# A change to a kernel

A Trainium2 kernel in raw Bass. Each change is traced through the code before it is run; then its result is given, and at the end why.

## The inputs

From the reference program:

~~~python
kernel_name = 'mk_conv_preact_d2_conv_nchw192_cf5e6d'
~~~

The reference program's inputs, by name, type and shape:

~~~text
x: float32 [16, 192, 56, 56]
L0_conv_Wk: float32 [192, 192]
L0_conv_Wv: float32 [192, 192]
L0_conv_Wr: float32 [192, 192]
L0_conv_Wo: float32 [192, 192]
L0_conv_ln_g: float32 [192]
L0_conv_ln_b: float32 [192]
L0_conv_w_decay: float32 [192]
L0_conv_u: float32 [192]
L1_conv_g1: float32 [192]
L1_conv_b1: float32 [192]
L1_conv_g2: float32 [192]
L1_conv_b2: float32 [192]
L1_conv_W_in_x: float32 [384, 192]
L1_conv_W_in_z: float32 [384, 192]
L1_conv_conv_w_f: float32 [384, 4]
L1_conv_conv_b_f: float32 [384]
L1_conv_W_xproj_f: float32 [44, 384]
L1_conv_W_dt_f: float32 [384, 12]
L1_conv_dt_bias_f: float32 [384]
L1_conv_A_log_f: float32 [384, 16]
L1_conv_D_f: float32 [384]
L1_conv_conv_w_b: float32 [384, 4]
L1_conv_conv_b_b: float32 [384]
L1_conv_W_xproj_b: float32 [44, 384]
L1_conv_W_dt_b: float32 [384, 12]
L1_conv_dt_bias_b: float32 [384]
L1_conv_A_log_b: float32 [384, 16]
L1_conv_D_b: float32 [384]
L1_conv_W_out: float32 [192, 384]
L1_conv_b_out: float32 [192]
~~~

## The kernel

This version passes the check below. Parts that the changes do not touch are left out, as marked.

~~~python
from contextlib import ExitStack
import concourse.bass as bass
from concourse import mybir
F32 = mybir.dt.float32
ALU = mybir.AluOpType
ACT = mybir.ActivationFunctionType
B, C, L = 16, 192, 3136
CP, CJ = 96, 2
T, NC = 448, 7
EJ = 3
NS = 16
R = 12
CLAMP = 30.0
NI = 2 * NC
NP = NS // 2
PER = EJ * NP
Q = NI * PER
CHUNK = [(0, c) for c in range(NC)] + [(1, c) for c in reversed(range(NC))]
T1 = T + 1
# ... lines 20 to 22 left out
for _q in range(Q):
    NV.append(NV[-1] + ON_VECTOR[_q // NP % EJ][_q % NP])
AHEAD, LAG = 2, 2
NB, NH, NPR = 3, 3, 4
NXC, NDT, NDU, NR2 = 5, 3, 3, 3
DECAY, DUBANK, YBANK, WBANK = (0, 2), 4, 5, (6, 7)
class Waits:
    def __init__(self, e):
        self.e, self.at = e, {}
    def wait_ge(self, sem, value):
        if value > self.at.get(sem.num, 0):
            self.e.wait_ge(sem, value)
            self.at[sem.num] = value
def ch(c):
    return slice(c * T, (c + 1) * T)
def rev(ap, s):
    return ap[:, ::-1] if s else ap
def side_schedule():
    pe, act, dve, pool, sp = [], [], [], [], []
    def conv(i, e, t):
        if (i, e) == (0, 0):
            dve.append((t, "cd", i, e))
        else:
            pe.append((t, "cv", i, e))
        act.extend([(t + 1.9, "c1", i, e), (t + 2.6, "c2", i, e), (t + 3.2, "c3", i, e), (t + 3.9, "c4", i, e)])
        dve.append((t + 4.6, "xc", i, e))
    def step_size(i, e, t):
        pe.append((t, "t", i, e))
        act.extend([(t + 1, "t1", i, e), (t + 2, "t2", i, e), (t + 2.6, "t3", i, e)])
        dve.append((t + 2.9, "td", i, e))
        pool.append((t + 3.9, "du", i, e))
        pe.append((max(NP * (EJ * i + e) - 2, t + 4.5), "dp", i, e))
        o = max(t + 3.4, NP * (EJ * i + e - 2) - 0.5 if i else t)
        sp.extend([(o, "dd", i, e), (o + 0.02, "de", i, e), (t + 5 if i or e else o + 0.01, "ud", i, e)])
    def project(i, t, u, v):
        pe.append((t, "xp", i, 0))
        act.append((t + v, "p1", i, 0))
        sp.append((t + 1.5, "cw", i, 0))
        for e in range(EJ):
            step_size(i, e, t + u[e] if i or not e else (-1.9, 1)[e - 1])
        for G in range(4):
            r = PER * i - NP + 2 * G if i else -100
# ... lines 65 to 68 left out
    def gate(i, e, t):
        pe.append((t, "z", i, e))
        act.extend([(t + 2, "z1", i, e), (t + 2.7, "z2", i, e), (t + 3.3, "z3", i, e), (t + 4, "z4", i, e)])
        pool.append((t + 4.8, "g", i, e))
    for i in range(NI):
        s = CHUNK[i][0]
        t = PER * (i - 1) - 2.5 * (i > 1) if i else -60
        if not s:
# ... lines 77 to 85 left out
            for e, (u, v) in enumerate(((4.2, 6.4), (4.3, 8.6 if i > 1 else 7.4), (6.2, 11))):
                pe.append((t + u, "x", i, e))
                act.append((t + u + 1.2, "xe", i, e))
                conv(i, e, t + v)
            project(i, t + 15.6, (1.2, 1.7, 4.7), 1.2)
        else:
            sp += [(t - 8, "xl", i, 0), (t + 9, "nl", i, 0)]
            for e, v in enumerate((1.3, 6.0, 10.7)):
# ... lines 94 to 98 left out
            gate(i, 2, t + 33.4)
            for k in range(CJ):
                o = t + 2 * PER + (6.4, 7.9)[k]
                pe.append((o, "o", i, k))
                dve.append((o + 1.5, "ou", i, k))
            sp.append((o + 2.5, "out", i, 0))
            sp.append((t + PER + 4, "yl", i, 0))
        for e in range(EJ):
            t = NP * (EJ * i + e + 1) + LAG - 1
            if not s:
                act.append((t + 0.9, "ye", i, e))
            else:
                dve.append((t + 1.5, "ye", i, e))
        if not s:
# ... lines 113 to 123 stand in the diff
    read = {(name, i, e): t for p in plans[1:4] for t, name, i, e in p}
    release = {(name, i, e): read.get((last.get(name), i, e)) for _, name, i, e in plans[0]}
    for k, (t, name, i, e) in enumerate(a for a in plans[0] if a[1] not in ("dp", "gv", "gw", "gk", "oa")):
        banks = WBANK if t >= -10 else [*WBANK, 0, 1, 2, 3]
        b = banks[k % len(banks)] if t < -10 else min(banks, key=lambda n: until.get(n, -99))
        until[b] = release[name, i, e]
        jobs[name, i, e] = (k, b, used.get(b, 0))
        used[b] = used.get(b, 0) + 1
        if t < -10:
            first = dict(used)
    jobs["cv", 0, 0] = (None, DUBANK, 0)
    return plans, jobs, first
class Steps:
    def __init__(self, plan):
# ... lines 138 to 145 left out
def build(nc, d, ctx):
    def sb(name, shape, dt=F32):
        return ctx.enter_context(nc.sbuf_tensor(name, shape, dt))
    def sem(name):
        return ctx.enter_context(nc.semaphore(name))
# ... lines 151 to 175 left out
    gs = sb("gs", [CP, 6, CJ])
    st = sb("st", [CP, CJ, NC, 6])
    eps = sb("eps", [128, 1])
    x1 = sb("x1", [CP, CJ, L])
# ... lines 180 to 183 left out
    arena = sb("arena", [128, arena_n])
    ps = ctx.enter_context(nc.psum_tensor("ps", [128, 8, 512], F32))
    s_ld = [sem(f"x_loaded{c}") for c in range(NC)]
    s_last = sem("last_x_stored")
# ... lines 188 to 203 left out
    s_w = sem("weights_loaded")
    s_we = sem("weights_exp")
    s_wv = sem("weights_vec")
    s_wb = sem("weights_bias")
    s_ws, s_wm = sem("first_stats"), sem("first_mean")
    s_wz, s_wg, s_wd = sem("zero_set"), sem("taps_built"), sem("taps_stored")
    all_w = 16 * len(loads)
    class Norm:
        def __init__(self, ph, banks):
            self.v, self.t, self.a = sem(ph + "_stat_vec"), sem(ph + "_stat_sum"), sem(ph + "_stat_exp")
            self.pm, self.pv = (ps[0:CP, b, 0:CJ] for b in banks)
        def vector(self, e, w, base):
            w.wait_ge(self.t, 1)
            e.tensor_tensor(gs[:, 0, :], mv[:, :, 0], self.pm, ALU.subtract).then_inc(self.v, 1)
            w.wait_ge(self.v, base + 1)
            e.tensor_tensor(gs[:, 1, :], gs[:, 0, :], gs[:, 0, :], ALU.mult).then_inc(self.v, 1)
            w.wait_ge(self.v, base + 2)
            e.tensor_tensor(gs[:, 2, :], mv[:, :, 1], gs[:, 1, :], ALU.add).then_inc(self.v, 1)
            w.wait_ge(self.t, 2)
            e.tensor_scalar(gs[:, 3, :], self.pv, 1e-5, None, ALU.add, ALU.bypass).then_inc(self.v, 1)
            w.wait_ge(self.a, 2)
            e.scalar_tensor_tensor(gs[:, 5, :], self.pm, -1.0, gs[:, 4, :], ALU.mult, ALU.mult).then_inc(self.v, 1)
            return base + 5
        def tensor(self, e, w, base):
# ... lines 228 to 230 left out
            e.matmul(self.pv, grp[:, :], gs[:, 2, :], start=True, stop=True).then_inc(self.t, 1)
        def scalar(self, e, w, base):
            w.wait_ge(self.v, base + 4)
            e.activation(gs[:, 3, :], gs[:, 3, :], ACT.Ln).then_inc(self.a, 1)
            w.wait_ge(self.a, 1)
            e.activation(gs[:, 4, :], gs[:, 3, :], ACT.Exp, scale=-0.5).then_inc(self.a, 1)
    b_v0, b_t0, b_a0, b_ws, b_bm, b_bi, b_k = (sem("b_" + k) for k in (
        "stat_vec", "stat_sum", "stat_exp", "scaled", "bias_sum", "bias", "k"))
    KB = 4
    def chunk_of(c):
        return x1[:, :, ch(c)] if c else x0[:, :, :]
    def product(e, b, m, s, t):
        f, r = chunk_of(s), chunk_of(NC - 1 - s)
        o = C * m
        for i in range(CJ):
            last = dict(start=i == 0, stop=i == 1)
            if t == 0:
                k = e.matmul(ps[:, b, 0:T], ws[:, i, o:o + 128], f[:, i, :], **last)
            if t == 1:
                k = e.matmul(ps[:, b, 0:T], ws[:, i, o:o + 128], rev(r[:, i, :], 1), **last)
            if t == 2:
                e.matmul(ps[0:64, b, 0:T], ws[:, i, o + 128:o + C], f[:, i, :], **last)
                k = e.matmul(ps[64:128, b, 0:T], ws[:, i, o + 128:o + C], rev(r[:, i, :], 1), **last)
        return k
    class Before:
        def __init__(self, e, w):
            self.e, self.w = e, w
        def merge(self):
            for j in range(CJ):
                self.e.bn_aggr(mv[:, j, :], st[:, j, :, :].rearrange("p a b -> p (a b)")).then_inc(b_v0, 1)
# ... lines 261 to 263 left out
        def centre(self, b):
            self.e.tensor_tensor(gs[:, 0, :], mv[:, :, 0], ps[0:CP, b, 0:CJ], ALU.subtract).then_inc(b_v0, 1)
        def square(self):
            self.w.wait_ge(b_v0, 3)
            self.e.activation(gs[:, 1, :], gs[:, 0, :], ACT.Square).then_inc(b_a0, 1)
        def variance(self, b):
            self.w.wait_ge(b_a0, 1)
            self.e.matmul(ps[0:CP, b, CJ:2 * CJ], grp[:, :], mv[:, :, 1], start=True, stop=False)
            self.e.matmul(ps[0:CP, b, CJ:2 * CJ], grp[:, :], gs[:, 1, :], start=False, stop=True).then_inc(b_t0, 1)
        def root(self, b):
            e, w = self.e, self.w
            w.wait_ge(b_t0, 1)
            e.activation(gs[:, 3, :], ps[0:CP, b, CJ:2 * CJ], ACT.Ln, bias=eps[0:CP, :]).then_inc(b_a0, 1)
            w.wait_ge(b_a0, 2)
            e.activation(gs[:, 4, :], gs[:, 3, :], ACT.Exp, scale=-0.5).then_inc(b_a0, 1)
        def scaled(self):
            self.w.wait_ge(b_a0, 3)
            for i in range(CJ):
                self.e.activation(ws[:, i, :], w0[:, i, :], ACT.Copy, scale=gs[:, 4, i:i + 1]).then_inc(b_ws, 1)
        def shift(self, b):
            e, w = self.e, self.w
            w.wait_ge(b_a0, 3)
            e.scalar_tensor_tensor(gs[:, 5, :], ps[0:CP, b, 0:CJ], -1.0, gs[:, 4, :], ALU.mult, ALU.mult).then_inc(b_v0, 1)
        def bias(self, b):
            e = self.e
            self.w.wait_ge(b_v0, 4)
            for m in (1, 2):
                for k in range(2):
                    n = 2 * CJ + 2 * (m - 1) + k
                    o = ps[:, b, n:n + 1]
                    for i in range(CJ):
                        g = gs[:, 5, i:i + 1]
# ... lines 296 to 306 left out
        def first_keys(self):
            self.w.wait_ge(b_ws, 2)
            self.w.wait_ge(s_ld[0], 16)
            product(self.e, KB, 0, 0, 0).then_inc(b_k, 1)
    with nc.Block() as blk:
        @blk.sync
        def _(e):
            for dst, src in loads:
                e.dma_start(dst[:], src).then_inc(s_w, 16)
            for c in range(NC):
                e.dma_start(chunk_of(c), x_of(d["x"], 0)[:, :, ch(c)]).then_inc(s_ld[c], 16)
            e.dma_start(x1[:, :, ch(0)], x_of(d["x"], 0)[:, :, ch(0)]).then_inc(s_last, 16)
            e.wait_ge(s_wz, 1)
            e.dma_start(xd[NC][:, :, 0:3], zero[:, :, :]).then_inc(s_wd, 16)
            for k, s in enumerate((1, 0)):
                e.wait_ge(s_wg, k + 1)
                e.dma_start(dd[s], diag[:, :, :, :]).then_inc(s_wd, 16)
                e.wait_ge(s_wd, 16 * (k + 2))
        @blk.scalar
        def _(e):
            e.preload_act_table_set("natural_log_exp_and_others")
            e.wait_ge(s_w, all_w)
            e.activation(wuv[:, :, 2], wuv[:, :, 0], ACT.Exp).then_inc(s_we, 1)
            for s in range(2):
                e.activation(Am[s][:, :, :], Am[s][:, :, :], ACT.Exp).then_inc(s_we, 1)
            e.wait_ge(s_wv, 3)
            e.activation(wuv[:, :, 3], wuv[:, :, 3], ACT.Exp).then_inc(s_we, 1)
            p = Before(e, e)
            p.square()
            p.root(3)
            p.scaled()
            p.biases(3)
        @blk.vector
        def _(e):
            e.wait_ge(s_w, all_w)
            e.wait_ge(s_we, 1)
            e.tensor_scalar(wuv[:, :, 2], wuv[:, :, 2], -1.0, None, ALU.mult, ALU.bypass).then_inc(s_wv, 1)
            e.wait_ge(s_wv, 1)
            e.tensor_tensor(wuv[:, :, 3], wuv[:, :, 2], wuv[:, :, 1], ALU.add).then_inc(s_wv, 1)
            e.wait_ge(s_wv, 2)
            e.tensor_scalar(wuv[:, :, 3], wuv[:, :, 3], 40.0, None, ALU.min, ALU.bypass).then_inc(s_wv, 1)
            e.wait_ge(s_we, 4)
            e.tensor_scalar(wuv[:, :, 3], wuv[:, :, 3], -1.0, None, ALU.add, ALU.bypass)
            e.wait_ge(s_wb, 8)
            e.tensor_copy(outb[:, :], ps[0:CP, 0, 0:CJ])
            e.tensor_copy(bxz[:, 0, :], ps[:, 1, 0:EJ])
            e.tensor_copy(bxz[:, 1, :], ps[:, 2, 0:EJ])
            e.tensor_scalar(bxz[:, 2, :], ps[:, 2, 0:EJ], CLAMP, None, ALU.add, ALU.bypass)
            for j in range(CJ):
                e.tensor_scalar(wo[j][:, :], wo[j][:, :], lnv[:, 0, j:j + 1], -1.0, ALU.mult, ALU.mult)
                e.tensor_scalar(wx[:, j, :], wx[:, j, :], vec1[:, 0, j:j + 1], None, ALU.mult, ALU.bypass)
                e.tensor_scalar(wz[:, j, :], wz[:, j, :], vec1[:, 2, j:j + 1], None, ALU.mult, ALU.bypass)
            e.memset(eps[:, :], 1e-5)
            e.memset(half[:, :], -0.6931471805599453)
            for s in range(2):
                e.tensor_scalar(Am[s][:, :, :], Am[s][:, :, :], -1.0, None, ALU.mult, ALU.bypass)
                e.tensor_scalar(vece[s][:, 3, :], vece[s][:, 0, :], CLAMP, None, ALU.add, ALU.bypass)
                for j in range(EJ):
                    e.tensor_scalar(skipd[:, s, j, :], ident[:, :], vece[s][:, 2, j:j + 1], None, ALU.mult, ALU.bypass)
            e.memset(zero[:, :, :], 0.0).then_inc(s_wz, 1)
            for s in (1, 0):
                if not s:
                    e.wait_ge(s_wd, 32)
                for j in range(EJ):
                    for k in range(4):
                        m = e.tensor_scalar(diag[:, j, k, :], ident[:, :], tap[:, s, 4 * j + k:4 * j + k + 1], None,
                                            ALU.mult, ALU.bypass)
                m.then_inc(s_wg, 1)
            for c in range(NC):
                e.wait_ge(s_ld[c], 16)
                for j in range(CJ):
                    e.bn_stats(st[:, j, c, :], chunk_of(c)[:, j, :]).then_inc(s_ws, 1)
            e.wait_ge(s_ws, 2 * NC)
            p = Before(e, e)
            p.merge()
            e.wait_ge(s_wm, 1)
            p.centre(3)
            p.shift(3)
        @blk.tensor
        def _(e):
            e.wait_ge(s_w, all_w)
            for o in range(CJ):
                e.matmul(ps[0:CP, 0, o:o + 1], wo[0][:, o * CP:(o + 1) * CP], lnv[:, 1, 0:1], start=True, stop=False)
                e.matmul(ps[0:CP, 0, o:o + 1], wo[1][0:64, o * CP:(o + 1) * CP], lnv[0:64, 1, 1:2], start=False,
                         stop=True).then_inc(s_wb, 1)
            for i, (wt, b) in enumerate(((wx, 1), (wz, 3))):
                for o in range(EJ):
                    for j in range(CJ):
                        m = e.matmul(ps[:, 1 + i, o:o + 1], wt[:, j, o * 128:(o + 1) * 128], vec1[:, b, j:j + 1],
                                     start=j == 0, stop=j == 1)
                    m.then_inc(s_wb, 1)
            p = Before(e, e)
            p.mean(3).then_inc(s_wm, 1)
            p.variance(3)
            p.bias(3)
            p.first_keys()
    at = [0]
    def take(*shape, parts=128, phase=None):
        if phase is not None:
            at[0] += (phase - at[0]) % 4
        n = 1
        for s in shape:
            n *= s
        o = at[0]
        at[0] += n
        assert at[0] <= arena_n, at[0]
        v = arena[0:parts, o:o + n]
        if len(shape) == 2:
            v = v.rearrange("p (a b) -> p a b", a=shape[0])
        elif len(shape) == 3:
            v = v.rearrange("p (a b c) -> p a b c", a=shape[0], b=shape[1])
        return v
    NU = 3 * NC
    MID = NC // 2
    CLOSE = [(MID, MID)] + [(s, c) for s in range(MID + 1, NC) for c in (s, NC - 1 - s)]
    GATES = [(0, MID), (2, MID)]
    for _s in range(MID + 1, NC):
        GATES += [(0, _s), (0, NC - 1 - _s), (2, _s)]
    at[0] = 0
    ys = take(NU, T)
    sw = take(MID + 1, T)
    sg = take(len(GATES), T, phase=2)
    Ot = take(6, T1 + 3, phase=1)[:, :, 0:T1]
    s1 = take(2, T1)
    bq = take(3, 2 * T1)
    kk = take(2, T, phase=0)
    dn = take(3, 2 * T, phase=0)
    rc = take(2, T, phase=2)
    tn = take(2, T, phase=2)
# ... lines 436 to 441 stand in the diff
    b_bv, b_sc, b_dn, b_ca, b_ln, b_iv, b_tn, b_nw, b_y = (sem("b_" + k) for k in
                                                           ("bv", "scan", "dennum", "carry", "ln", "inv", "newt",
                                                            "newton", "y"))
    b_r, b_r1, b_r2, b_r3, b_rg = (sem("b_" + k) for k in ("recept", "rrelu", "rexp", "rln", "gate"))
    b_ha, b_h, b_mn, b_hc, b_sq, b_vr, b_rl, b_rs, b_hn, b_op, b_xo = (
        sem("b_" + k) for k in ("hadd", "h", "mean", "cent", "sq", "var", "rln2", "rsq", "hn", "out", "x"))
    b_hx, b_hv = sem("b_hadd_v"), sem("b_h_v")
    b_xb, b_t, b_xa = sem("b_x_biased"), sem("b_out_scaled"), sem("b_x_added")
    s_sw = [sem(f"y_swapped{s}") for s in range(MID + 1)]
    sems0 = [b_v0, b_t0, b_a0, s_last, b_ag, b_in, b_ws, b_bm, b_bi, b_k, b_v, b_kv, b_o, b_ed, b_s2, b_s1, b_eb, b_ea, b_bv,
             b_sc, b_dn, b_ca, b_ln, b_iv, b_tn, b_nw, b_y, b_r, b_r1, b_r2, b_r3, b_rg, b_ha, b_h, b_mn, b_hc, b_sq,
             b_vr, b_rl, b_rs, b_hn, b_op, b_xo, b_hx, b_hv, b_xb, b_t, b_xa, *s_sw, *s_ld]
    VB, JB = 5, (6, 7)
    def atile(u):
        b = 2 * (u % 2)
        return ps[:, b:b + 2, :].rearrange("p a b -> p (a b)")[:, 0:2 * T1]
    def seg(ap):
        return ap.rearrange("p (a b) -> p a b", a=2)[:, :, 1:T1]
# ... lines 460 to 470 left out
    BANKS = {MID: (JB, JB, JB), MID + 1: (JB, JB, (2, 3)), MID + 2: ((KB, VB), JB, JB),
# ... lines 472 to 491 left out
    def plan0():
        pe, act, dve, pool = [], [], [], []
        for m in range(len(GATES)):
            t = 1 + 1.2 * m
            pe.append((t, "r", m, 0))
            act += [(t + 0.7, "r1", m, 0), (t + 1.2, "r2", m, 0)]
        for s, t in HPOOL:
            pool.append((3 * s + 3.6 + (t or s == MID), "h", s, t))
        for s, t in HDVE:
            dve.append((23.6 + 0.01 * t, "h", s, t))
# ... lines 502 to 506 left out
        for n, (s, c) in enumerate(CLOSE):
# ... lines 508 to 511 left out
            dve.append((r["hc"], "hc", n, 0))
# ... lines 513 to 515 left out
        for m, (n, k) in enumerate(LAST):
            act.append((23.1 + 0.01 * m, "xb", n, k))
            dve += [((23.7, 24.2, 24.3, 24.4)[m // 2], "t", n, k), ((23.9, 24.25, 24.35, 24.45)[m // 2], "bn", n, k)]
            pool.append((24.1 + 0.1 * m, "xa", n, k))
# ... lines 520 to 522 left out
    def layer0_vector(e):
        w = Waits(e)
        for k in range(3):
            e.memset(Ot[:, 2 * k, 0:1], -1e38).then_inc(b_in, 1)
            e.memset(bq[:, k, 0:T1 + 1:T1], 0.0).then_inc(b_in, 1)
# ... lines 528 to 530 left out
        def side(g):
            for name, n, k in steps.due(g):
                if name == "h":
                    i = HDVE.index((n, k))
                    a, b, m, units = both_ways(n, k)
                    w.wait_ge(b_y, units)
# ... lines 537 to 553 left out
                if name == "xo":
                    x = x1[:, k, ch(c)]
# ... lines 556 to 558 left out
                    e.bn_stats(st[:, k, c, :], x).then_inc(b_ag, 1)
# ... lines 560 to 563 left out
                if name == "bn":
                    w.wait_ge(b_xa, LAST.index((n, k)) + 1)
                    e.bn_stats(st[:, k, c, :], x1[:, k, ch(c)]).then_inc(b_ag, 1)
        for U in range(ROUNDS):
            if U < NU:
                s, t = divmod(U, 3)
# ... lines 570 to 574 left out
                e.tensor_tensor_scan(Ot[:, 2 * t + s % 2, 1:T1], wuv[:, h, 2:3].to_broadcast([128, T]),
                                     kk[:, U % 2, :], Ot[:, 2 * t + 1 - s % 2, T:T1] if s else -1e38, ALU.add,
                                     ALU.max).then_inc(b_o, 1)
            u = U - 2
            if 0 <= u < NU:
                w.wait_ge(b_sc, u + 1)
                w.wait_ge(b_ca, min(u, NU - 4) + 1)
                w.wait_ge(b_y, u - 2)
# ... lines 583 to 586 left out
            if 0 <= u < NU:
# ... lines 588 to 590 left out
                e.scalar_tensor_tensor(bq[:, u % 3, T1 + 1:2 * T1], ps[:, VB, 0:T], bi[:, u % 3 // 2:u % 3 // 2 + 1],
                                       bq[:, u % 3, 1:T1], ALU.add, ALU.mult).then_inc(b_bv, 1)
            u = U - 3
            if 0 <= u < NU:
# ... lines 595 to 598 left out
            if 0 <= u < NU:
                w.wait_ge(b_ea, u + 1)
                w.wait_ge(b_bv, u + 1)
                w.wait_ge(b_ca, u - 2)
                w.wait_ge(b_in, 8)
                e.tensor_tensor_scan(atile(u), atile(u), bq[:, u % 3, :], 0.0, ALU.mult, ALU.add).then_inc(b_sc, 1)
            side(U)
        w.wait_ge(b_ag, 2 * NC)
        for j in range(CJ):
            e.bn_aggr(mv[:, j, :], st[:, j, :, :].rearrange("p a b -> p (a b)"))
    def busy(e, n, b):
        for _ in range(n):
            e.matmul(ps[:, b, 0:3 * 128], ident[:, :], skipd[:, 0, :, :].rearrange("p a b -> p (a b)"), start=True, stop=True)
    def layer0_tensor(e):
# ... lines 613 to 619 stand in the diff
                if name == "r":
                    t, s = GATES[n]
                    w.wait_ge(b_bi, 1)
                    w.wait_ge(b_rg, n - 1)
                    product(e, JB[n % 2], 2, s, t).then_inc(b_r, 1)
                    continue
                two = (n, n + 1) if n else (n,)
                s = CLOSE[n][0]
                if name == "mA":
                    w.wait_ge(b_rg, len(GATES))
                    if s < MID + 3:
                        w.wait_ge(b_h, HPOOL.index((s, 1 if s > MID else 0)) + 1)
                    if s == MID + 1:
                        w.wait_ge(b_xo, nth(0, 1) + 1)
                    if s == MID + 2:
                        w.wait_ge(b_kv, NU)
                        w.wait_ge(b_bv, NU)
                    if s == MID + 3:
                        w.wait_ge(b_hv, len(HDVE))
                        w.wait_ge(b_dn, NU)
# ... lines 640 to 656 left out
                if name == "o":
                    for m in two:
# ... lines 659 to 664 left out
                        if s == MID + 1 and k:
                            w.wait_ge(b_dn, NU - 1)
# ... lines 667 to 678 left out
        for U in range(ROUNDS):
            if U + 1 < NU:
                keys(U + 1)
            side(U - 0.5)
            if U < NU:
                w.wait_ge(b_bv, U)
                product(e, VB, 1, *divmod(U, 3)).then_inc(b_v, 1)
            side(U)
        w.wait_ge(b_rs, 5)
        busy(e, 6, KB)
    def layer0_scalar(e):
        w = Waits(e)
        def copy(u):
            w.wait_ge(b_k, u + 1)
            w.wait_ge(b_s2, u - 1)
            e.activation(kk[:, u % 2, :], ps[:, KB, 0:T], ACT.Copy).then_inc(b_kv, 1)
        steps = Steps(plan0_act)
        def side(g):
            for name, n, k in steps.due(g):
# ... lines 698 to 716 left out
                if name == "xb":
                    c = CLOSE[n][1]
                    w.wait_ge(b_v, NU)
                    w.wait_ge(s_last, 16)
                    e.activation(x1[:, k, ch(c)], chunk_of(c)[:, k, :], ACT.Identity, bias=outb[:, k:k + 1]).then_inc(b_xb, 1)
# ... lines 722 to 727 left out
        for U in range(ROUNDS):
            if U + 1 < NU:
                copy(U + 1)
            u = U - 2
            if 0 <= u < NU:
# ... lines 733 to 738 left out
            if U < NU:
                s, t = divmod(U, 3)
                if U + 3 < NU:
                    w.wait_ge(b_o, U + 1)
                    w.wait_ge(b_s1, U - 2)
                    e.activation(Ot[:, 2 * t + 1 - s % 2, 0:1], Ot[:, 2 * t + s % 2, T:T1], ACT.Copy).then_inc(b_ed, 1)
                w.wait_ge(b_s2, U + 1)
                b = bq[:, t, 1:T1]
# ... lines 747 to 749 left out
                e.activation(both(atile(U)), s1[:, U % 2, :].unsqueeze(1).to_broadcast([128, 2, T1]), ACT.Exp,
                             bias=wuv[:, t // 2, 2:3]).then_inc(b_ea, 1)
            u = U - 1
            if 0 <= u < NU - 3:
                w.wait_ge(b_sc, u + 1)
                e.activation(bq[:, u % 3, 0:T1 + 1:T1], atile(u)[:, T:2 * T1:T1], ACT.Copy).then_inc(b_ca, 1)
            side(U)
    def layer0_pool(e):
        w = Waits(e)
        steps = Steps(plan0_pool)
        def side(g):
            for name, s, k in steps.due(g):
                if name == "xa":
                    m = LAST.index((s, k))
                    x = x1[:, k, ch(CLOSE[s][1])]
# ... lines 765 to 770 left out
                w.wait_ge(b_y, units)
# ... lines 772 to 777 left out
        for U in range(ROUNDS):
            if U < NU:
                s, t = divmod(U, 3)
                w.wait_ge(b_o, U + 1)
                w.wait_ge(b_kv, U + 1)
                w.wait_ge(b_dn, U - 2)
                e.tensor_tensor(bq[:, t, 1:T1], kk[:, U % 2, :], Ot[:, 2 * t + s % 2, 1:T1],
                                ALU.subtract).then_inc(b_s2, 1)
                w.wait_ge(b_ed, U - 2)
                w.wait_ge(b_in, 8)
                w.wait_ge(b_ea, U - 1)
                e.tensor_tensor(s1[:, U % 2, 1:T1], Ot[:, 2 * t + s % 2, 0:T], Ot[:, 2 * t + s % 2, 1:T1],
                                ALU.subtract).then_inc(b_s1, 1)
            u = U - 2
            if 0 <= u < NU:
                w.wait_ge(b_iv, u + 1)
                w.wait_ge(b_y, u - 1)
                e.tensor_tensor(tn[:, u % 2, :], dn[:, u % 3, 0:T], rc[:, u % 2, :], ALU.mult).then_inc(b_tn, 1)
            u = U - 3
            if 0 <= u < NU:
# ... lines 798 to 809 stand in the diff
    xc = take(NXC, T, phase=0)
    dt = take(NDT, T, phase=2)
    du = take(NDU, T, phase=0)
    dt2 = take(NR2, 2, T)
    du2 = take(NR2, T, phase=0)
# ... lines 815 to 820 stand in the diff
    yf = take(EJ, T)
    gy = take(EJ, T)
    gz = take(EJ, T, phase=2)
# ... lines 824 to 835 stand in the diff
    c_t1, c_t2, c_t3, c_du, c_dp = (sem("c_" + k) for k in ("tabs", "texp", "tln", "du", "dups"))
    c_z1, c_z2, c_z3, c_z4, c_g = (sem("c_" + k) for k in ("zrel", "zexp", "zln", "zsig", "gate"))
    s_nw, s_xw, s_yw, s_cw, s_dg, s_out = (sem(k) for k in ("n_stored", "xp_stored", "y_stored", "bc_stored",
                                                            "taps_loaded", "x_stored"))
    s_xl, s_nl, s_yl = ([sem(f"{k}{b}") for b in range(2)] for k in ("xp_loaded", "n_loaded", "y_loaded"))
    s_dt, s_du = ([sem(f"{k}{b}") for b in range(n)] for k, n in (("dt_spread", 2 * NR2), ("du_spread", NR2)))
# ... lines 842 to 848 stand in the diff
            return
        w.wait_ge(c_wt, jobs[name, i, e][0] + 1)
    def bank_of(name, i, e=0):
        return jobs[name, i, e][1]
    def freed(w, name, i, e=0):
        _, b, k = jobs[name, i, e]
        w.wait_ge(c_wf[b], k + 1)
    def pair(q):
        r, p = divmod(q, NP)
        i, e = divmod(r, EJ)
        return r, i, e, p, CHUNK[i][0]
    def two(ap):
        return ap.rearrange("p (a b) -> p a b", a=2)[:, :, 0:T]
    def decays(q):
        b = DECAY[q % 2]
        return ps[:, b:b + 2, :].rearrange("p a b -> p (a b)")[:, 0:2 * T1]
    def b_loaded(w, i, p):
        w.wait_ge(s_bl[p // 2], 32 * (i + 1))
# ... lines 867 to 877 left out
    def layer1_tensor(e):
        w = Waits(e)
        n1.tensor(e, w, 0)
        before = Before(e, w)
# ... lines 882 to 884 left out
        def job(name, i, k):
            _, b, n = jobs[name, i, k]
            w.wait_ge(c_wf[b], n)
            return ps[:, b, 0:T]
        def side(g):
            for name, i, k in steps.due(g):
                s, c = CHUNK[i]
                if name == "dp":
# ... lines 893 to 896 left out
                    e.matmul(ps[:, DUBANK, 0:T], rep[64:128, :], du[64:128, r % NDU, :], start=True,
                             stop=True).then_inc(c_dp, 1)
# ... lines 899 to 918 left out
                if name == "cv":
                    if s:
                        w.wait_ge(s_xl[i % 2], 32 * ((i - NC) // 2 + 1))
                        w.wait_ge(s_dg, 16)
# ... lines 923 to 942 left out
                if name == "z":
                    w.wait_ge(s_nl[i % 2], 16 * ((i - NC) // 2 + 1))
# ... lines 945 to 949 left out
                if name == "gm":
                    job(name, i, k)
                    before.mean(bank_of("gm", 0)).then_inc(c_wt, 1)
                if name == "gv":
                    before.variance(bank_of("gm", 0))
                if name == "gw":
                    before.bias(bank_of("gm", 0))
                if name == "gk":
                    w.wait_ge(c_bv, NV[Q])
                    before.first_keys()
                if name == "oa":
# ... lines 961 to 964 left out
                if name == "o":
                    o = job(name, i, k)
                    for j in range(EJ - 1 if i == NI - 1 else 0, EJ):
# ... lines 968 to 974 left out
        for g in range(-2, Q + LAG):
            q = g - LAG
            if 0 <= q < Q:
# ... lines 978 to 983 left out
                if s and p == NP - 1:
                    w.wait_ge(s_yl[i % 2], 16 * ((i - NC) // 2 + 1))
# ... lines 986 to 993 left out
                            if a:
                                m.then_inc(c_sm, 1)
            side(g)
        side(Q + 200)
    def layer1_vector(e):
        w = Waits(e)
        w.wait_ge(n1.v, n1.vector(e, w, 0))
        e.tensor_scalar(nrm[:, 0, T:2 * T], x1[:, 1, ch(0)], gs[:, 4, 1:2], gs[:, 5, 1:2], ALU.mult,
                        ALU.add).then_inc(c_ns, 1)
        e.memset(xh[0][:, :, 0:3], 0.0).then_inc(c_pad, 1)
        for b in DECAY:
            e.memset(ps[:, b, T:T1], 0.0)
        steps = Steps(plan_dve)
        before = Before(e, w)
# ... lines 1008 to 1016 stand in the diff
                    before.merge()
                    continue
                if name == "gb":
                    filled(w, "gm", 0)
                    before.centre(bank_of("gm", 0))
                    continue
                if name == "gd":
                    before.shift(bank_of("gm", 0))
                    continue
                s, c = CHUNK[i]
                r = EJ * i + k
                if name == "nc":
                    filled(w, "n1", i)
                    b = bank_of("n1", i)
# ... lines 1031 to 1063 left out
                    e.scalar_tensor_tensor(o, ps[:, b, 0:T], 0.0, o, ALU.max, ALU.add).then_inc(c_wf[b], 1)
                if name == "ye":
                    n = EJ * (i - NC) + k
                    w.wait_ge(c_sm, NP * (r + 1))
                    w.wait_ge(c_g, n + 1)
                    if i > NC:
                        filled(w, "o", i - 1, CJ - 1)
                    e.tensor_tensor(gy[:, k, :], gz[:, k, :], ps[:, YBANK, 0:T], ALU.mult).then_inc(c_yv, 1)
                if name == "ou":
                    filled(w, "o", i, k)
                    b = bank_of("o", i, k)
                    x = x1[:, k, ch(c)]
                    e.scalar_tensor_tensor(x, ps[0:CP, b, 0:T], bout[:, k:k + 1], x, ALU.add,
                                           ALU.add).then_inc(c_wf[b], 1)
        def product(q):
# ... lines 1079 to 1084 stand in the diff
        def scan(q):
            r, i, k, p, s = pair(q)
            w.wait_ge(c_ex, 2 * q + 2)
            product_done(w, q)
            w.wait_ge(c_rs, q + 1)
            w.wait_ge(c_mc, q - NH + 1)
            w.wait_ge(c_ca, q - NH + 1)
            n = p - p % 2 + s
            e.tensor_tensor_scan(rev(hh[:, q % NH, 0:W2], s), rev(decays(q)[:, 0:W2], s), rev(bb[:, q % NB, 0:W2], s),
                                 car[:, 2 * k + p % 2, n:n + 1] if i % NC else 0.0, ALU.mult, ALU.add).then_inc(c_sc, 1)
        side(-10)
        for g in range(-AHEAD, Q):
            if g >= 0:
                scan(g)
            if g + AHEAD < Q and ON_VECTOR[(g + AHEAD) // NP % EJ][(g + AHEAD) % NP]:
                product(g + AHEAD)
            side(g)
        side(Q + 200)
    def layer1_scalar(e):
# ... lines 1104 to 1106 left out
        before = Before(e, w)
        def side(g):
            for name, i, k in steps.due(g):
                s, c = CHUNK[i]
                r = EJ * i + k
                if name == "gq":
                    before.square()
                    continue
                if name == "ge":
                    before.root(bank_of("gm", 0))
                    continue
                if name == "gs":
                    before.scaled()
                    continue
                if name == "gi":
                    before.biases(bank_of("gm", 0)).then_inc(c_wf[bank_of("gm", 0)], 1)
                    continue
                if name == "ns":
                    w.wait_ge(n1.v, 5)
                    if i > 1:
                        filled(w, "x", i - 2, EJ - 1)
                        w.wait_ge(s_nw, 16 * (i - 1))
                    for j in range(CJ if i else 1):
                        e.activation(nrm[:, i % 2, j * T:j * T + T], x1[:, j, ch(c)], ACT.Identity,
                                     scale=gs[:, 4, j:j + 1], bias=gs[:, 5, j:j + 1]).then_inc(c_ns, 1)
# ... lines 1132 to 1149 left out
                if name == "xe":
                    filled(w, "x", i, k)
                    b = bank_of("x", i, k)
                    if i > 1:
                        filled(w, "cv", i - 2, EJ - 1)
                        w.wait_ge(s_xw, 16 * (i - 1))
# ... lines 1156 to 1176 left out
                if name == "p1":
                    filled(w, "xp", i)
                    b = bank_of("xp", i)
                    if i:
                        w.wait_ge(s_cw, 16 * i)
                        filled(w, "t", i - 1, EJ - 1)
                    e.activation(res[0:64, :], ps[0:64, b, 0:T], ACT.Identity, bias=ident[0:64, R:R + 1]).then_inc(c_wf[b], 1)
                if name == "t1":
                    filled(w, "t", i, k)
                    o = ps[:, bank_of("t", i, k), 0:T]
                    for h in range(2):
                        spread(w, s_dt, 2 * ((r - NDT) % NR2) + h, r - NDT)
# ... lines 1189 to 1198 left out
                if name == "ye":
                    w.wait_ge(c_sm, NP * (r + 1))
                    w.wait_ge(s_yw, 16 * i)
                    e.activation(gy[:, k, :], ps[:, YBANK, 0:T], ACT.Copy).then_inc(c_ya, 1)
                if name == "z1":
# ... lines 1204 to 1209 left out
                    e.activation(o, o, ACT.Relu, bias=bxz[:, 2, k:k + 1]).then_inc(c_z1, 1)
                if name == "z2":
                    n = EJ * (i - NC) + k
                    o = ps[:, bank_of("z", i, k), 0:T]
                    w.wait_ge(c_z1, n + 1)
                    e.activation(o, o, ACT.Exp, scale=-1.0, bias=CLAMP).then_inc(c_z2, 1)
                if name == "z3":
                    n = EJ * (i - NC) + k
                    o = ps[:, bank_of("z", i, k), 0:T]
                    w.wait_ge(c_z2, n + 1)
                    e.activation(o, o, ACT.Ln, bias=1.0).then_inc(c_z3, 1)
                if name == "z4":
                    n = EJ * (i - NC) + k
                    b = bank_of("z", i, k)
                    w.wait_ge(c_z3, n + 1)
                    w.wait_ge(c_g, n)
                    e.activation(zs[:, :], ps[:, b, 0:T], ACT.Exp, scale=-1.0).then_inc(c_wf[b], 1)
        def decay(q):
            r, i, k, p, s = pair(q)
            spread(w, s_dt, 2 * (r % NR2) + p % 2, r)
            if q < 2:
                for b in range(4):
                    w.wait_ge(c_wf[b], first.get(b, 0))
            w.wait_ge(c_sc, q - 1)
            for a in range(2):
                n = p - p % 2 + a
                e.activation(two(decays(q))[:, a, :], dt2[:, r % NR2, p % 2, :], ACT.Exp,
                             scale=Am[s][:, 2 * k + p % 2, n:n + 1]).then_inc(c_ex, 1)
# ... lines 1238 to 1243 stand in the diff
            e.activation(bb[:, q % NB, T:T1], car[:, 2 * k + p % 2, n:n + 1] if i % NC else zero[:, 0, 0:1],
                         ACT.Copy).then_inc(c_rs, 1)
        def carry(q):
            r, i, k, p, s = pair(q)
            w.wait_ge(c_sc, q + 1)
            h = hh[:, q % NH, :]
            n = p - p % 2
            e.activation(car[:, 2 * k + p % 2, n:n + 2], h[:, 0:T1 + 1:T1] if s else h[:, T - 1:W2:T1],
                         ACT.Copy).then_inc(c_ca, 1)
        side(-10)
        for g in range(-1, Q + 1):
            if g + 1 < Q:
                decay(g + 1)
                reset(g + 1)
# ... lines 1258 to 1260 left out
        side(Q + 200)
    def layer1_pool(e):
# ... lines 1263 to 1266 left out
        def side(g):
            for name, i, k in steps.due(g):
# ... lines 1269 to 1271 left out
                    freed(w, "n1", i)
                    for j in range(CJ):
                        o = nrm[:, i % 2, j * T:j * T + T]
                        e.tensor_tensor(o, o, tmp[:, 2, :], ALU.mult).then_inc(c_nm, 1)
                if name == "du":
                    freed(w, "t", i, k)
                    freed(w, "cv", i, k)
                    w.wait_ge(c_dp, r - NDU + 1)
                    spread(w, s_du, (r - NDU) % NR2, r - NDU)
                    e.tensor_tensor(du[:, r % NDU, :], dt[:, r % NDT, :], xc[:, r % NXC, :],
                                    ALU.mult).then_inc(c_du, 1)
                if name == "g":
                    freed(w, "z", i, k)
                    e.tensor_tensor(gz[:, k, :], gz[:, k, :], zs[:, :], ALU.mult).then_inc(c_g, 1)
        def product(q):
# ... lines 1287 to 1292 stand in the diff
        def output(q):
            r, i, k, p, s = pair(q)
            w.wait_ge(c_sc, q + 1)
            w.wait_ge(s_cl[p // 2], 32 * (i + 1))
            w.wait_ge(c_sm, q - NPR + 1)
            e.tensor_tensor(pr[:, q % NPR, :].rearrange("p (a b) -> p a b", a=2), two(hh[:, q % NH, :]),
                            cr[:, p - p % 2:p - p % 2 + 2, :], ALU.mult).then_inc(c_mc, 1)
        side(-10)
        for g in range(-AHEAD, Q + 1):
            if g >= 1:
                output(g - 1)
            if g + AHEAD < Q and not ON_VECTOR[(g + AHEAD) // NP % EJ][(g + AHEAD) % NP]:
                product(g + AHEAD)
            side(g)
        side(Q + 200)
    def layer1_sync(e, xnext, xout):
        w = Waits(e)
        for name, i, k in Steps(plan_sp).due(Q + 200):
            if name == "dg":
                filled(w, "cv", NC - 1 if i else NI - 1, EJ - 1)
                e.dma_start(diag[:, :, :, :], dd[i]).then_inc(s_dg, 16)
                continue
            if name == "pl":
                e.dma_start(x0[:, :, :], xnext[:, :, ch(0)]).then_inc(s_ld[0], 16)
                continue
            s, c = CHUNK[i]
            if name == "nw":
                w.wait_ge(c_nm, 2 * i + 2)
                e.dma_start(nd[c], nrm[:, i % 2, :].rearrange("p (j t) -> p j t", j=CJ)).then_inc(s_nw, 16)
            if name == "nl":
                w.wait_ge(s_nw, 16 * NC)
# ... lines 1324 to 1327 left out
                e.dma_start(nrm[:, i % 2, :].rearrange("p (j t) -> p j t", j=CJ), nd[c]).then_inc(s_nl[i % 2], 16)
            if name == "xw":
                for j in range(EJ):
                    freed(w, "x", i, j)
                e.dma_start(xd[c], xh[i % 2][:, :, 3:T + 3]).then_inc(s_xw, 16)
            if name == "xl":
                w.wait_ge(s_xw, 16 * NC)
# ... lines 1335 to 1337 left out
                e.dma_start(xh[i % 2][:, :, 0:T], xd[c]).then_inc(s_xl[i % 2], 16)
                e.dma_start(xh[i % 2][:, :, T:T + 3], xd[c + 1][:, :, 0:3]).then_inc(s_xl[i % 2], 16)
            if name == "cw":
                freed(w, "xp", i)
                for G in range(4 if i >= 2 else 0):
                    w.wait_ge(s_bl[G], 32 * (i - 1))
                    w.wait_ge(s_cl[G], 32 * (i - 1))
                e.dma_start(cd[i % 2], res[32:64, :]).then_inc(s_cw, 16)
            if name == "bl":
                w.wait_ge(s_cw, 16 * (i + 1))
                if i:
                    for q in (PER * i - NP + 2 * k, PER * i - NP + 2 * k + 1):
                        product_done(w, q)
                for j in range(2):
                    e.dma_start(br[64 * j:64 * j + 64, 2 * k:2 * k + 2, :],
                                cd[i % 2, 4 * k + 2 * j:4 * k + 2 * j + 2, :].unsqueeze(0).to_broadcast([64, 2, T])).then_inc(s_bl[k], 16)
            if name == "cl":
                w.wait_ge(s_cw, 16 * (i + 1))
                w.wait_ge(c_mc, PER * i - NP + 2 * k + 2)
                for j in range(2):
                    e.dma_start(cr[64 * j:64 * j + 64, 2 * k:2 * k + 2, :],
                                cd[i % 2, NS + 4 * k + 2 * j:NS + 4 * k + 2 * j + 2, :].unsqueeze(0).to_broadcast(
                                    [64, 2, T])).then_inc(s_cl[k], 16)
            if name in ("dd", "de"):
# ... lines 1362 to 1365 left out
                for j in range(2):
                    e.dma_start(dt2[64 * j:64 * j + 64, r % NR2, h, :],
                                dt[64 * h:64 * h + 64, r % NDT, :]).then_inc(s_dt[2 * (r % NR2) + h], 16)
            if name == "ud":
# ... lines 1370 to 1372 left out
                for j in range(2):
                    e.dma_start(du2[64 * j:64 * j + 64, r % NR2, :],
                                du[0:64, r % NDU, :]).then_inc(s_du[r % NR2], 16)
            if name == "ys":
                w.wait_ge(c_ya, EJ * (i + 1))
                e.dma_start(yd[i], gy[:, :, :]).then_inc(s_yw, 16)
            if name == "yl":
                w.wait_ge(s_yw, 16 * NC)
                if i > NC:
                    w.wait_ge(c_sm, PER * i)
                e.dma_start(yf[:, :, :], yd[c]).then_inc(s_yl[i % 2], 16)
            if name == "out":
                freed(w, "o", i, 0)
                freed(w, "o", i, 1)
                if not c:
                    e.dma_start(xout[:, :, ch(c)], x1[:, :, ch(c)]).then_inc(s_last, 16)
                    continue
                e.dma_start(xout[:, :, ch(c)], x1[:, :, ch(c)]).then_inc(s_out, 16)
                w.wait_ge(s_out, 16 * (i - NC + 1))
                e.dma_start(x1[:, :, ch(c)], xnext[:, :, ch(c)]).then_inc(s_ld[c], 16)
        w.wait_ge(s_out, 16 * (NC - 1))
        w.wait_ge(s_dg, 32)
    with nc.Fori(0, B) as b:
        xnext, xout = x_of(d["x"][1:B + 1], b), x_of(d["out"], b)
        with nc.Block() as blk:
            @blk.gpsimd
            def _(e):
# ... lines 1400 to 1406 stand in the diff
        with nc.Block() as blk:
            @blk.sync
            def _(e):
                layer1_sync(e, xnext, xout)
            blk.gpsimd(layer1_pool)
            blk.scalar(layer1_scalar)
            blk.vector(layer1_vector)
            blk.tensor(layer1_tensor)
    with nc.Block() as blk:
        @blk.sync
        def _(e):
            for k in (s_last, *s_ld):
                e.wait_ge(k, 16)
def kernel(**inputs):
# ... lines 1421 to 1449 left out
    for s, sfx in enumerate("fb"):
# ... lines 1451 to 1468 left out
~~~

## The check

Each version is built for the chip and then run in the instruction-level simulator with its race detector on. The run must end, and the outputs must be finite and agree with the reference within bounds. A version can fail by a data race, a semaphore race, a deadlock, NaN or inf, wrong values, a read of memory that it has not written, or a refusal by the build. The simulator fills memory that was never written with NaN and refuses most reads of bytes that still belong to an earlier tile.

## Change 1, to the kernel above

~~~diff
--- before.py
+++ after.py
@@ -113,11 +113,11 @@
             sp.append((t + 1.5, "ys", i, 0))
     sp += [(PER * (NC - 2) + 13, "dg", 1, 0), (PER * (NI - 2) + 13, "dg", 0, 0)]
     sp.append((PER * NC, "pl", NI - 1, 0))
-    dve += [(PER * (i + 2) + 12 if i < NI - 2 else Q - 9, "st", CHUNK[i][1], 0) for i in range(NC, NI - 1)]
-    dve += [(PER * 9 + 20, "st", 0, 0), (Q - 8.5, "ga", 0, 0), (Q - 6.5, "gb", 0, 0), (Q - 2.5, "gd", 0, 0)]
-    pe += [(Q - 7.5, "gm", 0, 0), (Q - 4.5, "gv", 0, 0), (Q - 1.5, "gw", 0, 0), (Q + 0.2, "oa", NI - 1, 0),
+    dve += [(t, "st", c, 0) for c, t in enumerate((-58.05, -58.04, -56.5, -50, -49.9, -49.8, -44.3))]
+    dve += [(Q - 14.5, "ga", 0, 0), (Q - 12.5, "gb", 0, 0), (Q - 8.5, "gd", 0, 0)]
+    pe += [(Q - 13.5, "gm", 0, 0), (Q - 10.5, "gv", 0, 0), (Q - 7.5, "gw", 0, 0), (Q + 0.2, "oa", NI - 1, 0),
            (Q + 0.3, "oa", NI - 1, 1), (Q + 9, "gk", 0, 0)]
-    act += [(Q - 5.5, "gq", 0, 0), (Q - 3.5, "ge", 0, 0), (Q - 3.4, "gs", 0, 0), (Q - 0.5, "gi", 0, 0)]
+    act += [(Q - 11.5, "gq", 0, 0), (Q - 9.5, "ge", 0, 0), (Q - 9.4, "gs", 0, 0), (Q - 6.5, "gi", 0, 0)]
     plans = [sorted(p, key=lambda a: a[0]) for p in (pe, act, dve, pool, sp)]
     jobs, used, until = {}, {}, {}
     last = dict(n1="nc", n2="nr", x="xe", cv="xc", xp="p1", t="td", z="z4", o="ou", gm="gi")
@@ -436,6 +436,7 @@
     sq = take(4, T)
     tt = take(8, T, parts=CP, phase=2)
     rd = take(4, T)
+    end0 = at[0]
     b_ag, b_in = (sem("b_" + k) for k in ("aggr", "init"))
     b_v, b_kv, b_o, b_ed, b_s2, b_s1, b_eb, b_ea = (sem("b_" + k) for k in
                                                          ("v", "kcopy", "max", "edge", "db", "da", "eb", "ea"))
@@ -613,7 +614,10 @@
         w = Waits(e)
         def keys(u):
             w.wait_ge(b_kv, u)
-            product(e, KB, 0, *divmod(u, 3)).then_inc(b_k, 1)
+            s, t = divmod(u, 3)
+            for c in (s, NC - 1 - s):
+                w.wait_ge(s_ld[c], 16)
+            product(e, KB, 0, s, t).then_inc(b_k, 1)
         steps = Steps(plan0_pe)
         def side(g):
             for name, n, k in steps.due(g):
@@ -798,12 +802,15 @@
                 w.wait_ge(b_nw, u + 1)
                 e.tensor_tensor(ys[:, u, :], dn[:, u % 3, T:2 * T], tn[:, u % 2, :], ALU.mult).then_inc(b_y, 1)
             side(U)
-    def layer0_sync(e):
+    def layer0_sync(e, xnext):
         for s in range(MID + 1):
             e.wait_ge(b_y, 3 * s + 3)
             for f in range(2):
                 e.dma_start(sw[64 - 64 * f:128 - 64 * f, s, :],
                             ys[64 * f:64 * f + 64, 3 * s + 2, :]).then_inc(s_sw[s], 16)
+        e.wait_ge(b_y, NU)
+        for c in range(NC):
+            e.dma_start(seen[c], xnext[:, :, ch(c)]).then_inc(s_seen[c], 16)
     at[0] = 0
     nrm = take(2, CJ * T, parts=CP)
     xh = [take(EJ, T + 3) for _ in range(2)]
@@ -815,6 +822,7 @@
     res = take(T)
     br = take(NP, T, phase=2)
     cr = take(NP, T, phase=2)
+    rings = at[0]
     bb = take(NB, 2 * T1)
     hh = take(NH, 2 * T1 + 2, phase=0)[:, :, 0:2 * T1]
     pr = take(NPR, 2 * T)
@@ -824,12 +832,19 @@
     zs = take(T, phase=0)
     car = take(2 * EJ, NP)
     tmp = gz[0:CP, :, :]
+    at[0] = max(at[0], end0)
+    seen = [take(CJ, T, parts=CP)]
+    for c in range(NC - 1):
+        o = rings + c * CJ * T
+        seen.append(arena[0:CP, o:o + CJ * T].rearrange("p (j t) -> p j t", j=CJ))
+    assert rings + (NC - 1) * CJ * T <= rings + NB * 2 * T1 + NH * (2 * T1 + 2)
     plans, jobs, first = side_schedule()
     plan_pe, plan_act, plan_dve, plan_pool, plan_sp = plans
     n1 = Norm("c", (5, 6))
     c_ex, c_rs, c_bv, c_bp, c_sc, c_ca, c_mc, c_sm, c_ya, c_yv = (
         sem("c_" + k) for k in ("decay", "reset", "bprod_v", "bprod_p", "scan", "carry", "mulc", "sum", "yfwd", "ybwd"))
     c_wt, c_cd, c_st = sem("c_job"), sem("c_conv_v"), sem("c_stat")
+    s_seen = [sem(f"next_x_loaded{c}") for c in range(NC)]
     c_wf = [sem(f"c_free{b}") for b in range(8)]
     c_ns, c_nc, c_nq, c_nr, c_nm = (sem("c_" + k) for k in ("nsc", "ncen", "nsq", "nrs", "nrm"))
     c_pad, c_xh, c_c1, c_c2, c_c3, c_c4 = (sem("c_" + k) for k in ("pad", "halo", "crel", "cexp", "cln", "csig"))
@@ -842,7 +857,7 @@
     s_bl, s_cl = ([sem(f"{k}{G}") for G in range(4)] for k in ("b_loaded", "c_loaded"))
     sems1 = [n1.v, n1.t, n1.a, c_ex, c_rs, c_bv, c_bp, c_sc, c_ca, c_mc, c_sm, c_ya, c_yv, c_wt, c_cd, c_st, *c_wf, c_ns, c_nc,
              c_nq, c_nr, c_nm, c_pad, c_xh, c_c1, c_c2, c_c3, c_c4, c_t1, c_t2, c_t3, c_du,
-             c_dp, c_z1, c_z2, c_z3, c_z4, c_g, s_nw, s_xw, s_yw, s_cw, s_dg, s_out, *s_xl, *s_nl, *s_yl, *s_dt, *s_du, *s_bl, *s_cl]
+             c_dp, c_z1, c_z2, c_z3, c_z4, c_g, s_nw, s_xw, s_yw, s_cw, s_dg, s_out, *s_xl, *s_nl, *s_yl, *s_dt, *s_du, *s_bl, *s_cl, *s_seen]
     def filled(w, name, i, e=0):
         if (name, i, e) == ("cv", 0, 0):
             w.wait_ge(c_cd, 4)
@@ -1008,9 +1023,9 @@
         def side(g):
             for name, i, k in steps.due(g):
                 if name == "st":
-                    w.wait_ge(s_ld[i], 16)
+                    w.wait_ge(s_seen[i], 16)
                     for j in range(CJ):
-                        e.bn_stats(st[:, j, i, :], chunk_of(i)[:, j, :]).then_inc(c_st, 1)
+                        e.bn_stats(st[:, j, i, :], seen[i][:, j, :]).then_inc(c_st, 1)
                     continue
                 if name == "ga":
                     w.wait_ge(c_st, 2 * NC)
@@ -1079,6 +1094,7 @@
             r, i, k, p, s = pair(q)
             w.wait_ge(c_dp, r + 1)
             b_loaded(w, i, p)
+            w.wait_ge(c_st, 2 * NC)
             w.wait_ge(c_sc, q - NB + 1)
             e.tensor_tensor(two(bb[:, q % NB, :]), ps[:, DUBANK, 0:T].unsqueeze(1).to_broadcast([128, 2, T]),
                             br[:, p - 1:p + 1, :], ALU.mult).then_inc(c_bv, 1)
@@ -1238,6 +1254,7 @@
         def reset(q):
             r, i, k, p, s = pair(q)
             n = p - p % 2 + 1 - s
+            w.wait_ge(c_st, 2 * NC)
             w.wait_ge(c_sc, q - NB + 1)
             if i % NC:
                 w.wait_ge(c_ca, q - PER + 1)
@@ -1287,6 +1304,7 @@
             r, i, k, p, s = pair(q)
             spread(w, s_du, r % NR2, r)
             b_loaded(w, i, p)
+            w.wait_ge(c_st, 2 * NC)
             w.wait_ge(c_sc, q - NB + 1)
             e.tensor_tensor(two(bb[:, q % NB, :]), du2[:, r % NR2, :].unsqueeze(1).to_broadcast([128, 2, T]),
                             br[:, p:p + 2, :], ALU.mult).then_inc(c_bp, 1)
@@ -1400,7 +1418,9 @@
                 for q in sems1:
                     e.sem_clear(range(q.num, q.num + 1))
                 layer0_pool(e)
-            blk.sync(layer0_sync)
+            @blk.sync
+            def _(e):
+                layer0_sync(e, xnext)
             blk.scalar(layer0_scalar)
             blk.vector(layer0_vector)
             blk.tensor(layer0_tensor)
~~~

### Trace

1. The diff, hunk by hunk.
 - The plan moves the seven "st" jobs to t from -58.05 to -44.3. It moves ga/gb/gd to Q-14.5/-12.5/-8.5, gm/gv/gw to Q-13.5/-10.5/-7.5, and gq/ge/gs/gi to Q-11.5/-9.5/-9.4/-6.5.
 - `end0 = at[0]` records the end of the layer 0 arena.
 - `keys(u)` gains waits on `s_ld[s]` and `s_ld[NC-1-s]`.
 - `layer0_sync` takes `xnext` and, after `b_y >= NU`, loads seven chunks into `seen[c]`, incrementing `s_seen[c]`.
 - `rings` marks the start of bb. `seen[0]` lies past both layers, and `seen[1..6]` lie over bb/hh. `s_seen` is created and added to `sems1`.
 - "st" waits on `s_seen[i]` and reads `seen[i]`.
 - Both `product`s and `reset` wait for `c_st >= 14`.
 - The sync block of layer 0 gets a wrapper that passes `xnext`.

2. Arena sums, in fp32 words.
 - Layer 0: ys ends at 9408, sw at 11200, sg (start 11202) at 16130. Ot (start 16133) ends at 18845, s1 at 19743, bq at 22437. kk (start 22440) ends at 23336, dn at 26024, rc (start 26026) at 26922, tn at 27818, sq at 29610, tt at 33194, rd at 34986.
 - Layer 1: nrm 1792, xh 4498, xc (start 4500) 6740, dt (start 6742) 8086, du (start 8088) 9432, dt2 12120, du2 13464, res 13912. br (start 13914) ends at 17498 and cr at 21082, so `rings` is 21082. bb ends at 23776, hh at 26476, pr at 30060, car at 34592.
 - `seen[0]` takes 34986 to 35882, which is 3584 bytes beyond the earlier maximum. `arena_n` is set in left-out lines, so whether `assert at[0] <= arena_n` holds cannot be formed here.
 - The new assert compares 6*896 = 5376 with 2694 + 2700 = 5394. It holds.

3. Do the loads into `seen[1..6]`, words 21082 to 26458, hit live layer 0 data? They cover the tail of bq, all of kk and dn, and the head of rc. Sync waits for `b_y >= 21`. The 21st y reads dn and tn. Its tn comes after `b_iv` 21, and the scan of unit 20 needed `b_bv` 21 and `b_ca` 18, which is every carry copy. kk's last readers, the max scan (`b_o`) and the `s2` subtract, precede the bq product. By the printed lines these buffers are finished. The left-out norm lines might reuse one; that is not guessed at.

4. Can the clear of `sems1` on the Pool queue erase an increment of `s_seen`? The clears stand before `layer0_pool(e)`, and `b_y` is incremented only inside it. The chain is clear, then `b_y` = 21, then the sync wait, then the DMAs. The previous value is consumed by the seven vector waits of layer 1, one block earlier. The clear is ordered on both sides.

5. Layer 1 use of the overlaid ring. The vector engine runs `side(-10)` before its first `product`, so all seven "st" jobs (t < -10) are issued first. Each waits for a full 16 on its own semaphore. bb is written by the two products and `reset`, all behind `c_st >= 14`. hh is written by `scan`, which waits for `c_rs >= q+1`, so it follows `reset`. pr starts at 26476, beyond 26458. The added waits come after `side(-10)` on their engines, and the vector work that they need lies in its `side(-10)`, so no cycle closes. `bn_stats` reads 448 contiguous SBUF words on 96 partitions at the same dtype as before, which is legal.

6. The earlier normalisation chain. With PER = 24 and Q = 336, gm is at 322.5 and gi at 329.5. The last z is at 321.4 and is released near 325.4, while the "o" jobs of i = 13 come from 342.4. The plan allots the bank with the smallest release time and the jobs carry `c_wf` counts. gs rows 4 and 5 are rewritten near Q-9; their "ns" readers belong to the forward half. Nothing conflicts.

7. Which waits left with the old "st"? Formerly vector waited on `s_ld[i]` for chunks 6 to 0 inside layer 1, and the end of the block carried that order to every layer 0 reader. Now the printed layer 1 code waits only on `s_ld[0]`, in `first_keys`. The load of chunk 3 is issued in "out" at i = 10: `e.dma_start(x1[:, :, ch(c)], xnext[:, :, ch(c)]).then_inc(s_ld[c], 16)`. The sync tail waits only for `s_out` and `s_dg`. The wait on `s_out` before the load covers the store, not the load.

8. Do the waits in `keys` replace them for each reader? Pairs by unit: u = 1, 2 wait on chunks 0 and 6; u = 3..5 on 1 and 5; u = 6..8 on 2 and 4; u = 9..11 on 3. `product(e, VB, 1, ...)` for unit U follows `keys(U+1)` and its predecessors, so it is covered; unit 0 uses chunk 0.

9. The third reader on the tensor queue is "r". GATES[0] is (0, 3), and `t, s = GATES[n]` gives t = 0, s = 3. `product(e, JB[n % 2], 2, s, t)` therefore reads `chunk_of(3)`, which is x1[:, :, ch(3)]. Its plan time is 1 + 1.2*0 = 1. The queue at U = 0 runs keys(1) and value product 0. At U = 1 it runs keys(2), then `side(0.5)` with this job, before value product 1. Only `s_ld[0]` and `s_ld[6]` have been waited for. The job's own waits are `b_bi >= 1` and `b_rg >= -1`. The wait for `s_ld[3]` comes with keys(9), at U = 8. GATES[1] at 2.2 also reads chunk 3. GATES[2] is (0, 4) at 3.4 and reads chunk 4, whose wait comes with keys(6) at U = 5.

10. Does anything else order it? In the first iteration the preamble's vector block waits on every `s_ld[c]`, so that pass is clean. From the second iteration the writer is the DMA of step 7. Later waits on `s_out` concern other DMAs of the same queue. The Trainium skill's page on DMA bandwidth and descriptors says completion is not FIFO per issuing engine and that only the full semaphore count shows the data landed. A block end orders engine streams, but the kernel's own closing waits on `s_last` and `s_ld` indicate that DMAs outlive it. Left-out tensor lines 882-884 and 961-964 could hold a wait; none is printed.

11. Later readers. "xb" waits for `b_v >= NU`, past every key wait. The closing jobs follow the full set of gates. Only the early "r" jobs are exposed.

12. Weighing. The unordered pair is the DMA write of x1 chunk 3 from the previous iteration's layer 1 against the gate matmul at U = 1. Values would probably be right, since the load is issued long before, but no semaphore proves it. The unseen `arena_n` is the other risk, and it would be met earlier as a build refusal, though nothing printed shows it. The forecast is a data race on x1, first met in the second trip of the batch loop.

Verdict before the run: it fails with a data race (chance of passing: 24 in 100).

### Result

The version passed the check. It also gave the right result on a Trainium2 chip.

## Why change 1 passed

A near version failed with a data race:

~~~text
RaceCondition: Single-core race (core 0)
READ(x1) without proper synchronization with prior op WRITE(x1) that updates x_loaded1 to 16, but this READ only waited on x_loaded1 >= 0 since its last clear or decrement (16 increments before that are not counted). The prior op is SDMA packets on HWDGE queue of SP (qSPDynamicHW) engines 0,1,2,3,4,5,6,7,8,9,10,11,12,13,14,15 (#605 on engine 0).
[cut]
~~~

From that version to this one:

~~~diff
--- before.py
+++ after.py
@@ -615,5 +615,8 @@
         def keys(u):
             w.wait_ge(b_kv, u)
-            product(e, KB, 0, *divmod(u, 3)).then_inc(b_k, 1)
+            s, t = divmod(u, 3)
+            for c in (s, NC - 1 - s):
+                w.wait_ge(s_ld[c], 16)
+            product(e, KB, 0, s, t).then_inc(b_k, 1)
         steps = Steps(plan0_pe)
         def side(g):
~~~

The place most at risk is x1 chunk 1. The old "st" jobs waited on `s_ld[i]`. The new ones wait on `s_seen[i]`, so nothing in layer 1 any longer waits for that load.

Sync issues stores and loads for c = 6, 5, 4, 3, 2, 1. Its last effective wait on `s_out` is for 96, after the store of chunk 1 and before the load of chunk 1; the closing `w.wait_ge(s_out, 16 * (NC - 1))` asks for the same 96 again, and `Waits` drops it. The deciding rule is in the Trainium skill's page on DMA bandwidth and descriptors: a DMA's semaphore increment is a strongly ordered write that lands only after every earlier write from that SDMA engine. The store of chunk 1 is queued behind the loads of chunks 6 to 2. If it runs on the same 16 engines, the full `s_out` shows those loads landed. The load of chunk 1 follows that store, and only the chunk 0 store, counted on `s_last`, comes after it in the output sequence.

The near version's message fits: it names `x_loaded1`, not 6 or 3, although chunks 6 and 3 are read earlier. The unguarded read is likely keys(3), whose product reads chunk 1.

In this version keys(3) has s = 1, so `w.wait_ge(s_ld[c], 16)` runs for chunks 1 and 5 before that product. Later tensor reads of chunk 1 follow on the same queue.

The trace in hindsight. Step 10 went wrong: "Later waits on `s_out` concern other DMAs of the same queue." It took "not FIFO per issuing engine" as removing all order. The page's exception is a later DMA on fewer engines than the earlier one. The same passage says a strongly ordered increment follows every earlier write from its engine.

Tracing "out" would have shown the load of chunk 3 issued at i = 10, the stores of chunks 2 and 1 behind it at i = 11 and 12, and the wait for 96 covering them. That the stores use all 16 engines is likely, from 96 partitions; the message lists engines 0 to 15 only for the load.

Step 9 is right that the gate at U = 1 has no wait on `s_ld[3]`, but it needs none. The same order covers its reads of chunk 4. So the last sentence of step 11, that the early "r" jobs are exposed, is false too. Step 12 therefore named a race that is absent, and it missed that chunk 1 is the load no later `s_out` covers. Step 8 had already found the wait that guards it. The arena bound left open in step 2 held, since the version built.

To carry over. When a change removes the waits on a DMA's own semaphore, list the later DMAs of the same queue that are fully waited for and run on the same SDMA engines: their strongly ordered increments cover earlier writes there. The loads issued after the last such DMA need a wait of their own before the first reader.
